# A change to a kernel

A Trainium2 kernel in raw Bass. Each change is traced through the code before it is run; then its result is given, and at the end why.

## The inputs

From the reference program:

~~~python
kernel_name = 'mk_adj_seq_d1_adj_r2_2829be'
_drawn_inputs = setup_inputs
def setup_inputs(seed: int=0):
    np.random.seed(seed)
    _w = jnp.asarray
    def _rec_inputs():
        import jax
        import jax.numpy as jnp
        _gk = jax.random.key(seed)
        x = 7.22e-05 + 1 * jax.random.normal(jax.random.fold_in(_gk, 1), (8, 1024, 256), jnp.float32)
        _a = jax.random.bernoulli(jax.random.fold_in(_gk, 2), 0.00390625, (8, 1024, 1024))
        adj = _a.astype(jnp.int32)
        return (x, adj)
    x, adj = _rec_inputs()
    def _L0_gnn_setup():
        import jax, jax.numpy as jnp
        import numpy as np
        B, N, E, FF, L = (8, 1024, 256, 128, 2)
        LN_EPS = 1e-05
        SCALE = float(np.sqrt(FF))
        def layer_norm(x, g, b):
            m = jnp.mean(x, axis=-1, keepdims=True)
            v = jnp.mean(jnp.square(x - m), axis=-1, keepdims=True)
            return (x - m) * jax.lax.rsqrt(v + LN_EPS) * g + b
        key = jax.random.key(seed)
        ks = jax.random.split(key, 9)
        s = 0.02
        node_fts = jax.random.normal(ks[0], (B, N, E), jnp.float32)
        rel_edges = jax.random.randint(ks[1], (B, N, N), 0, 2, jnp.int32)
        Wq = jax.random.normal(ks[2], (L, FF, E), jnp.float32) * s
        bq = jnp.zeros((L, FF), jnp.float32)
        Wk = jax.random.normal(ks[3], (L, FF, E), jnp.float32) * s
        bk = jnp.zeros((L, FF), jnp.float32)
        Wc = jax.random.normal(ks[4], (L, E, E), jnp.float32) * s
        ln_g = jnp.ones((L, E), jnp.float32)
        ln_b = jnp.zeros((L, E), jnp.float32)
        return {'node_fts': node_fts, 'rel_edges': rel_edges, 'Wq': Wq, 'bq': bq, 'Wk': Wk, 'bk': bk, 'Wc': Wc, 'ln_g': ln_g, 'ln_b': ln_b}
    _L0_gnn_all = _L0_gnn_setup()
    _L0_gnn_in = {k: v for k, v in _L0_gnn_all.items() if k in ('Wq', 'bq', 'Wk', 'bk', 'Wc', 'ln_g', 'ln_b')}
    del _L0_gnn_all
    return {'x': x, 'adj': adj, 'L0_gnn_Wq': _L0_gnn_in['Wq'], 'L0_gnn_bq': _L0_gnn_in['bq'], 'L0_gnn_Wk': _L0_gnn_in['Wk'], 'L0_gnn_bk': _L0_gnn_in['bk'], 'L0_gnn_Wc': _L0_gnn_in['Wc'], 'L0_gnn_ln_g': _L0_gnn_in['ln_g'], 'L0_gnn_ln_b': _L0_gnn_in['ln_b']}
def setup_inputs(seed=0):
    import zlib
    import numpy as np
    out = dict(_drawn_inputs(seed))
    spreads = {'L0_gnn_bq': (0.0, 0.8),
     'L0_gnn_bk': (0.0, 0.8),
     'L0_gnn_ln_g': (1.0, 0.2),
     'L0_gnn_ln_b': (0.0, 0.1)}
    factors = {'L0_gnn_Wq': 2.953, 'L0_gnn_Wk': 2.811}
    for name, (base, spread) in spreads.items():
        noise = np.random.default_rng([zlib.crc32(name.encode()), seed]).standard_normal(out[name].shape)
        drawn = base * np.exp(spread * noise) if base else spread * noise
        out[name] = jnp.asarray(drawn.astype(out[name].dtype))
    for name, factor in factors.items():
        out[name] = (out[name] * factor).astype(out[name].dtype)
    return out
~~~

## The kernel

This version passes the check below. Parts that the changes do not touch are left out, as marked.

~~~python
import concourse.bass as bass
from concourse import mybir
from contextlib import ExitStack
def gnn_kernel(nc, x, adj, wq, bq, wk, bk, wc, ln_g, ln_b, out):
    fp32 = mybir.dt.float32
    fp32r = mybir.dt.float32r
    bf16 = mybir.dt.bfloat16
    fp16 = mybir.dt.float16
    int32 = mybir.dt.int32
    ALU = mybir.AluOpType
    ACT = mybir.ActivationFunctionType
    AX = mybir.AxisListType
    P = 128
    NG, N, D = x.shape
    L, F, _ = wq.shape
    TILES = N // P
    DT = D // P
    PAIRS = NG // 2
    HALF = N // 2
    BANK = 512
    STAGES = 2 * L
    STEPS = STAGES * TILES
    EPS = 1e-5
    PENALTY = -2.0 ** 64
    SCALE = float(F) ** 0.5
    NO_EDGE = -PENALTY / SCALE / 2
    SCHEDULE = [[("z", 2, 0), ("xT", 0, 1)], [("z", 3, 0), ("xT", 1, 1)], [("q", 0, 1)], [("k", 0, 1), ("xT", 2, 1)],
                [("z", 0, 1)], [("z", 1, 1), ("xT", 3, 1)], [("k", 1, 1)], [("q", 1, 1)]]
    AHEAD = [("wqk", 0), ("xT", 0), ("xT", 1), ("xT", 2), ("xT", 3), ("q", 0), ("k", 0), ("k", 1), ("q", 1)]
    BEHIND = [("reach", 0), ("wc", 0), ("z", 0), ("z", 1)]
    FIRST_SCHEDULE = [[], [("z", 2, 0), ("z", 3, 0)], [("peak", 1, 0), ("wqk", 1, 0), ("wc", 1, 0)],
                      [("xT", 0, 1), ("xT", 1, 1)], [("xT", 2, 1), ("xT", 3, 1)], [("q", 0, 1), ("k", 0, 1)],
                      [("z", 0, 1), ("z", 1, 1)], [("k", 1, 1), ("q", 1, 1)]]
    PEAKS = {2: ("peak", 0, 0), 4: ("peak", 1, 0)}
    FIRST_Q = AHEAD.index(("q", 0))
    FIRST_GROUPS = len(AHEAD + BEHIND)
    WIDE = FIRST_GROUPS + sum(map(len, FIRST_SCHEDULE[:3]))
    WARM_UP = 7
    ADJ_RING = 4
    FIRST_ADJ = 8
    RING = 4
    LAG = 3
    UP = 2.0 ** 15
    EXPONENT = 0x7F800000
    ONE_BIT = 2.0 ** 23
    LEAST_WEIGHT = 2.0 ** -20
    LEAST_REACH = 2.0 ** -12
    HALF_UP = 13
    SHIFT = 14
    PRODUCT = 2.0 ** -SHIFT
    LATE_NORMS = 4
    NORM_REACH = float(D) ** 0.5
# ... lines 53 to 56 left out
    with ctx:
        def sb(name, shape, dt=fp32):
            return ctx.enter_context(nc.sbuf_tensor(name, shape, dt))
        def pb(name, shape):
            return ctx.enter_context(nc.psum_tensor(name, shape, fp32))
        def sem(name):
            return ctx.enter_context(nc.semaphore(name))
        def split(name, shape):
            return sb(name + "_high", shape, fp16), sb(name + "_low", shape, fp16)
        ident = sb("ident", [P, P])
        b_sb = sb("b_sb", [P, 2, L])
        gain = sb("gain", [P, L, D])
        shift = sb("shift", [P, L, D])
        minus_half = sb("minus_half", [P, 1])
        eps = sb("eps", [P, 1])
        table_loaded = sb("table_loaded", [P, 1])
        wqk = [split(f"wqk{k}", [P, 2, DT * F]) for k in range(L)]
        wcT = [split(f"wcT{k}", [P, DT, D]) for k in range(L)]
        nodes = [sb(f"nodes{s}", [P, TILES, D]) for s in range(4)]
# ... lines 76 to 88 left out
        wqk_in = landing[2][:, :].rearrange("p (l m d) -> p l m d", l=L, m=2)
        wc_in = landing[3][:, :].rearrange("p (l a d) -> p l a d", l=L, a=DT)
        late_probs = adj_in[:, 0, :].bitcast(fp32)
        peaks = sb("peaks", [P, NG, TILES // 2])
        peak = sb("peak", [P, NG])
        sums = sb("sums", [P, 2 * L])
        b_sum = sb("b_sum", [P, L])
        reach = sb("reach", [P, 2 * L])
# ... lines 97 to 131 left out
        scores_ps = pb("scores_ps", [P, N])
# ... lines 133 to 135 left out
        wqk_arrived = [sem(f"wqk_arrived{k}") for k in range(L)]
        wc_arrived = sem("wc_arrived")
        biases_in = sem("biases_in")
        vectors_in = sem("vectors_in")
        constants = sem("constants")
        x_in = [[sem(f"x_in{s}{j}") for j in range(TILES // 2)] for s in range(4)]
        stored = [[sem(f"stored{s}{j}") for j in range(TILES // 2)] for s in range(4)]
        adj_arrived = [sem(f"adj_arrived{r}") for r in range(FIRST_ADJ)]
        penalties = sem("penalties")
# ... lines 145 to 154 left out
        peaks_made = sem("peaks_made")
# ... lines 156 to 165 left out
        b_sums_made = sem("b_sums_made")
# ... lines 167 to 199 left out
        def node_set(p, s):
            return (p + s // STAGES) % 2 * 2 + s % 2
        def scale_of(p, s):
            return 2 * (p + s // STAGES) + s % 2 if s % STAGES < 2 else NG
        def scale_round(i):
            return {0: 0, 1: 1, NG: 2}.get(i, i // 2 + 2)
        def x_scaled_at(i):
            return 4 * scale_round(i) + 3
        def scaled_at(i):
            return scale_round(i) + 1
        FIRST_PEAK = TILES + 2
        def peaks_in(p, last, g):
            if p == 0 and g < 2:
                return [(1, 2 * g + i) for i in range(2)]
            i = g - FIRST_PEAK
            return [(2 * (p + 1) + i % 2, i // 2)] if 0 <= i < TILES and not last else []
        EARLY = TILES
        def make_penalty(engine, wait_ge, p, n, made):
            if n < 2 * TILES:
                r, loads = n % FIRST_ADJ, n // FIRST_ADJ + 1
            else:
                r, loads = n % ADJ_RING, 2 + 4 * p + (n - 2 * TILES) // ADJ_RING + 1
            wait_ge(adj_arrived[r], 16 * loads)
            engine.tensor_scalar(penalty[n // TILES % 2][:, n % TILES, :], adj_slot[r], 0.0, PENALTY,
                                 ALU.is_equal, ALU.mult).then_inc(made, 1)
        def bank(n):
            return (proj_ps + ctx_ps)[n % 4] if n < WIDE else proj_ps[n % 2]
        def bank_free(n):
            return n - 3 if n < WIDE else n - 1
        def bank_as(n, kind):
            ps = bank(n)[:, :]
            return ps if kind in ("q", "k") else ps.rearrange("p (a c) -> p a c", a=2)
# ... lines 232 to 239 left out
        def groups_of(last, g):
            s, t = g // TILES, g % TILES
            made = stage_groups(last, s)
            first = [(kind, j, 0, len(AHEAD) + i) for i, (kind, j) in enumerate(BEHIND)] if g == 0 else []
            return first + [(kind, j, on, groups_ahead(last, s) + made.index((kind, j, on)))
                            for kind, j, on in scheduled(last, s, t)]
        PAIR_GROUPS = sum(len(stage_groups(False, s)) for s in range(1, STAGES + 1))
        PRODUCTS_DONE = [4 * i for i in range(3)] + [12 + 5 * i for i in range(PAIRS - 1)]
        W_UP_MADE = (3, 9)
        W_DONE = (6, 13)
        SPREAD = ("peak", "reach")
# ... lines 251 to 260 left out
        AHEAD_GROUPS = [(kind, j, 0, i) for i, (kind, j) in enumerate(AHEAD)]
# ... lines 262 to 266 left out
        FIRST = range(TILES)
        BODY = range(TILES, STEPS + TILES)
        LATE = STEPS - 1
        def tile_of(last, u):
            return {LATE - 1: LATE, LATE: LATE - 1}.get(u, u) if last else u
        def exists(p, last, u):
            return u >= 0 and not (last and u >= STEPS)
# ... lines 274 to 279 left out
        def _(sp):
            def load_adj(graph, t, r):
                sp.dma_start(adj_slot[r], adj_v[graph, t]).then_inc(adj_arrived[r], 16)
            def load_x(p, side, j):
                into = node_set(p, side)
                sp.dma_start(nodes[into][:, 2 * j:2 * j + 2, :], x_v[2 * p + side, j]).then_inc(x_in[into][j], 16)
# ... lines 286 to 294 left out
            def step(p, last, g):
                s, t = g // TILES, g % TILES
                pair = [(side, (g - TILES * (2 + side) - 7) // 2) for side in range(2)
                        if (g - TILES * (2 + side) - 7) % 2 == 0
                        and 0 <= g - TILES * (2 + side) - 7 < TILES]
                for side, j in pair:
                    made = node_set(p, side)
                    if last and side == 1 and j == TILES // 2 - 1:
                        for i, a in enumerate((1, 0)):
                            sp.wait_ge(last_tiles_made, LATE_NORMS - 1 + i)
                            sp.dma_start(out_v[p * 2 + side, j][:, a, :],
                                         nodes[made][:, 2 * j + a, :]).then_inc(stored[made][j], 16)
                        continue
                    by_pool = TILES * (2 + side) + 2 * j + 2
                    if last and by_pool > STEPS - LATE_NORMS:
                        sp.wait_ge(last_tiles_made, by_pool - (STEPS - LATE_NORMS))
                        by_pool = STEPS - LATE_NORMS
                    sp.wait_ge(nodes_made, p * STEPS + by_pool)
                    sp.dma_start(out_v[p * 2 + side, j],
                                 nodes[made][:, 2 * j:2 * j + 2, :]).then_inc(stored[made][j], 16)
                if exists(p, last, g - 1) and not (last and g - 1 == LATE):
                    transpose(p, g - 1)
                if s == 4 and not last and t < ADJ_RING:
                    sp.wait_ge(penalties, p * 16 + (24 + t + 1 - EARLY))
                    load_adj(p * 2 + 3, ADJ_RING + t, t)
                if s == 1 and not last and t < ADJ_RING:
                    sp.wait_ge(penalties, p * 16 + (16 - EARLY))
                    sp.wait_ge(early_penalties, EARLY)
                    load_adj(p * 2 + 2, t, t)
                if s == 1 and not last and t < TILES // 2:
                    for side in range(2):
                        if p > 0:
                            sp.wait_ge(stored[node_set(p + 1, side)][t], 16 * ((p + 1) // 2))
                        load_x(p + 1, side, t)
                if s == 3 and not last:
                    sp.wait_ge(penalties, p * 16 + (16 + t + 1 - EARLY))
                    load_adj(p * 2 + (2 if t < ADJ_RING else 3), (ADJ_RING + t) % TILES, t % ADJ_RING)
            def load_wqk(layer):
                for m, w in enumerate((wq, wk)):
                    sp.dma_start(wqk_in[:, layer, m, :], w[layer]).then_inc(wqk_arrived[layer], 16)
            load_wqk(0)
            for j in range(TILES // 2):
                load_x(0, 0, j)
            for layer in range(L):
                sp.dma_start(wc_in[:, layer], wc[layer].rearrange("(a p) d -> p a d", p=P)).then_inc(wc_arrived, 16)
            for layer in range(1, L):
                load_wqk(layer)
            for t in range(ADJ_RING):
                load_adj(0, t, t)
            for j in range(TILES // 2):
                load_x(0, 1, j)
            for t in range(ADJ_RING, FIRST_ADJ):
                load_adj(0, t, t)
            for g in FIRST:
                for n in range(2 * g - 2, 2 * g):
                    if 0 <= n < FIRST_ADJ:
                        sp.wait_ge((early_penalties, penalties)[n % 2], n // 2 + 1)
                        load_adj(1, n, n)
                step(0, False, g)
# ... lines 354 to 361 left out
        def _(pool):
            nc.gpsimd.memset(ident[:, :], 0.0).then_inc(constants, 1)
            pool.wait_ge(constants, 1)
            nc.gpsimd.affine_select(out=ident[:, :], in_=ident[:, :], compare_op=ALU.not_equal, fill=1.0,
                                    base=0, pattern=[[-1, P]], channel_multiplier=1).then_inc(constants, 1)
            nc.gpsimd.memset(minus_half[:, :], -0.5).then_inc(constants, 1)
            nc.gpsimd.memset(eps[:, :], EPS).then_inc(constants, 1)
            with nc.allow_non_contiguous_dma(reason="a few bias values, once"):
                for m, b in enumerate((bq, bk)):
                    pool.dma_start(b_sb[:, m, :], b.rearrange("l f -> f l")).then_inc(biases_in, 16)
            def scale_products(i, count, layer):
                cols, done = slice(i, i + count), PRODUCTS_DONE[scale_round(i)]
                pool.wait_ge(scale_step, 4 * scale_round(i) + 4)
                pool.wait_ge(weight_step, W_DONE[layer])
                nc.gpsimd.tensor_tensor(qk_up[:, cols], x_up[:, cols],
                                        w_qk_up[:, layer:layer + 1].to_broadcast([P, count]),
                                        ALU.mult).then_inc(product_step, 1)
                nc.gpsimd.tensor_tensor(qk_down[:, cols], x_down[:, cols],
                                        w_qk_down[:, layer:layer + 1].to_broadcast([P, count]),
                                        ALU.mult).then_inc(product_step, 1)
                pool.wait_ge(biases_in, 32)
                pool.wait_ge(product_step, done + 2)
                nc.gpsimd.tensor_tensor(exp_scale[:, cols], qk_down[:, cols], qk_down[:, cols],
                                        ALU.mult).then_inc(product_step, 1)
                for a in range(i, i + count):
                    nc.gpsimd.tensor_tensor(b_up[:, a, :], b_sb[:, :, layer], qk_up[:, a:a + 1].to_broadcast([P, 2]),
                                            ALU.mult).then_inc(product_step, 1)
                pool.wait_ge(product_step, done + 3 + count)
                nc.gpsimd.tensor_scalar(minus_scale[:, cols], exp_scale[:, cols], -1.0, 0.0,
                                        ALU.mult, ALU.add).then_inc(qk_scaled, 1)
            def z_products(i, count, layer):
                cols = slice(i, i + count)
                nc.gpsimd.tensor_tensor(z_down[:, cols], x_down[:, cols],
                                        w_c_down[:, layer:layer + 1].to_broadcast([P, count]),
                                        ALU.mult).then_inc(z_scaled, 1)
            scale_products(0, 1, 0)
            for n in range(0, 2 * TILES, 2):
                make_penalty(nc.gpsimd, pool.wait_ge, 0, n, early_penalties)
                if n == TILES - 2:
                    scale_products(1, 1, 0)
                    pool.wait_ge(weight_step, W_DONE[1])
                    pool.wait_ge(z_scaled, 1)
                    z_products(1, 1, 0)
                if n == TILES:
                    scale_products(NG, 1, 1)
                    z_products(NG, 1, 1)
                if n == 0:
                    for v_sb, v in ((gain, ln_g), (shift, ln_b)):
                        pool.dma_start(v_sb[:, :, :], v[None, :, :].to_broadcast([P, L, D])).then_inc(vectors_in, 16)
            pool.wait_ge(vectors_in, 32)
            pool.wait_ge(constants, 4)
            def norm(p, u):
                s, t = u // TILES, u % TILES
                layer, r = s // 2, u % RING
                done = p * (STEPS * 5) + 5 * u
                pool.wait_ge(moments_made, p * STEPS + (u + 1))
                nc.gpsimd.tensor_tensor(var_eps[:, :], moments[:, r, 1:2], eps[:, :],
                                        ALU.add).then_inc(norm_step, 1)
# ... lines 420 to 441 left out
            for i in range(LATE_NORMS):
# ... lines 443 to 445 left out
                nc.gpsimd.tensor_tensor(last_var_eps[:, i:i + 1], moments[:, r, 1:2], eps[:, :],
                                        ALU.add).then_inc(last_var_made, 1)
                pool.wait_ge(last_var_made, i + 1)
                nc.gpsimd.tensor_tensor(last_rstd[:, i:i + 1], last_var_eps[:, i:i + 1], minus_half[:, :],
                                        ALU.pow).then_inc(last_rstd_made, 1)
        @block.scalar
        def _(act):
            act.wait_ge(constants, 2)
            nc.scalar.activation(table_loaded[:, :], ident[:, 0:1], ACT.Exp)
            def projections(p, groups):
                for kind, j, s, n in groups:
                    if kind in SPREAD:
                        continue
                    act.wait_ge(proj_made, p * PAIR_GROUPS + (n + 1))
                    high, i = dest(kind, j, s, 0), scale_of(p, s)
                    if kind in ("q", "k"):
                        m, whole = ("q", "k").index(kind), p * STAGES * 4 + wholes_before(s, kind, j)
                        act.wait_ge(qk_scaled, scaled_at(i))
                        nc.scalar.activation(bank_as(n, kind), bank_as(n, kind), ACT.Identity, scale=PRODUCT,
                                             bias=b_up[:, i, m:m + 1]).then_inc(whole_made, 1)
                        act.wait_ge(whole_made, whole + 1)
                        nc.scalar.activation(high, bank_as(n, kind), ACT.Identity).then_inc(proj_high, 1)
                    elif kind == "z":
                        nc.scalar.activation(high, bank_as(n, kind), ACT.Identity, scale=PRODUCT).then_inc(proj_high, 1)
                    elif kind == "xT":
                        act.wait_ge(scale_step, x_scaled_at(i))
                        nc.scalar.activation(high, bank_as(n, kind), ACT.Identity,
                                             scale=x_up[:, i:i + 1]).then_inc(proj_high, 1)
                    else:
                        c = j if kind == "wqk" else L + j
                        act.wait_ge(weight_step, W_UP_MADE[c > 0])
                        nc.scalar.activation(high, bank_as(n, kind), ACT.Identity,
                                             scale=w_up[:, c:c + 1]).then_inc(proj_high, 1)
            def step(p, last, g):
                if p > 0 or g > 0:
                    projections(p, groups_of(last, g))
                if exists(p, last, g):
                    r = g % RING
                    act.wait_ge(masked, p * STEPS + (g + 1))
                    if p == 0 and g == 0:
                        act.wait_ge(tops_made, 1)
                    late = last and g == LATE
                    if g > 0 and not late:
                        act.wait_ge(lows16_made, p * STEPS + g)
                    i = scale_of(p, g // TILES)
                    act.wait_ge(qk_scaled, scaled_at(i))
                    nc.scalar.activation(exp_bias[:, r:r + 1], neg_max[:, r:r + 1], ACT.Identity,
                                         scale=exp_scale[:, i:i + 1]).then_inc(bias_ready, 1)
                    act.wait_ge(bias_ready, p * STEPS + (g + 1))
                    nc.scalar.activation(late_probs if late else probs_ps[:, :], masked_scores[:, :], ACT.Exp,
                                         bias=exp_bias[:, r:r + 1], scale=minus_scale[:, i:i + 1],
                                         accum_out=row_sum[:, r:r + 1]).then_inc(probs_made, 1)
                if p == 0 and g == 0:
                    projections(p, groups_of(last, g))
                if last and g == LATE:
                    act.wait_ge(ctx_made, p * STEPS + (g - RING + 1))
                    for h in range(2):
                        act.wait_ge(late_turned, h + 1)
                        nc.scalar.activation(late_part(0, h), late_bank(h), ACT.Identity,
                                             scale=UP).then_inc(late_highs, 1)
                elif exists(p, last, g):
                    act.wait_ge(probs_made, p * STEPS + (g + 1))
                    if g >= 2:
                        act.wait_ge(transposed[(g - 2) % RING], 16 * ((p * STEPS + g - 2) // RING + 1))
                    nc.scalar.activation(halves16[g % 2][:, 0, :], probs_ps[:, :], ACT.Identity,
                                         scale=UP).then_inc(highs16_made, 1)
            projections(0, AHEAD_GROUPS)
            for g in FIRST:
                step(0, False, g)
            for p in range(PAIRS):
# ... lines 516 to 518 left out
        def _(dve):
            def projections(p, last, groups):
                for kind, j, s, n in groups:
                    if kind == "reach":
                        dve.wait_ge(proj_made, p * PAIR_GROUPS + (n + 1))
                        nc.vector.tensor_reduce(out=reach[:, 1:2 * L],
                                                in_=bank(n)[:, 0:(2 * L - 1) * P].rearrange("p (a c) -> p a c", c=P),
                                                axis=AX.X, op=ALU.max).then_inc(proj_split, 1)
                        dve.wait_ge(proj_split, p * PAIR_GROUPS + (n + 1))
                        weight_scale(1, 1, 2 * L)
                        reach_floor(1)
                        dve.wait_ge(weight_step, W_DONE[1])
                        dve.wait_ge(scale_step, 4)
                        nc.vector.tensor_tensor(z_down[:, 0:1], x_down[:, 0:1], w_c_down[:, 0:1],
                                                ALU.mult).then_inc(z_scaled, 1)
                        continue
                    if kind == "peak":
                        graph = graph_of(p, s, j)
                        dve.wait_ge(proj_made, p * PAIR_GROUPS + (n + 1))
                        nc.vector.tensor_reduce(out=bound[:, graph:graph + 1], in_=bank(n)[:, 0:P], axis=AX.X,
                                                op=ALU.max).then_inc(proj_split, 1)
                        if j == 1:
                            dve.wait_ge(proj_split, p * PAIR_GROUPS + (n + 1))
                            first = graph_of(p, s, 0) if s > 0 else graph
                            graph_scale(first, graph - first + 1)
                        continue
                    dve.wait_ge(proj_high, highs_with(p, last, s, n))
                    high, low = dest(kind, j, s, 0), dest(kind, j, s, 1)
                    if kind in ("q", "k"):
                        nc.vector.tensor_tensor(low, bank_as(n, kind), high, ALU.subtract).then_inc(proj_split, 1)
                        continue
                    if kind == "z":
                        up = PRODUCT
                    elif kind == "xT":
                        i = scale_of(p, s)
                        dve.wait_ge(scale_step, x_scaled_at(i))
                        up = x_up[:, i:i + 1]
                    else:
                        c = j if kind == "wqk" else L + j
                        dve.wait_ge(weight_step, W_UP_MADE[c > 0])
                        up = w_up[:, c:c + 1]
                    nc.vector.scalar_tensor_tensor(out=low, in0=bank_as(n, kind), scalar=up, in1=high,
                                                   op0=ALU.mult, op1=ALU.subtract).then_inc(proj_split, 1)
            def chunk_peak(graph, j):
                held = node_set(graph // 2, graph % 2)
                dve.wait_ge(x_in[held][j], 16 * (graph // 4 + 1))
                nc.vector.tensor_reduce(out=peaks[:, graph, j:j + 1],
                                        in_=nodes[held][:, 2 * j:2 * j + 2, :].rearrange("p a d -> p (a d)"),
                                        axis=AX.X, op=ALU.max, apply_absolute_value=True).then_inc(peaks_made, 1)
            def graph_peak(graph):
                dve.wait_ge(peaks_made, TILES // 2 * (graph + 1) if graph < 2 else TILES * (graph // 2 + 1))
                nc.vector.tensor_reduce(out=peak[:, graph:graph + 1], in_=peaks[:, graph, :], axis=AX.X,
                                        op=ALU.max).then_inc(peak_made, 1)
            def weight_scale(nth, first, last_col):
                cols, done = slice(first, last_col), W_DONE[0] * nth
                nc.vector.tensor_single_scalar(reach[:, cols], reach[:, cols], LEAST_WEIGHT,
                                               ALU.max).then_inc(weight_step, 1)
                dve.wait_ge(weight_step, done + 1)
                nc.vector.tensor_single_scalar(reach_exponent[:, cols], reach[:, cols].bitcast(int32), EXPONENT,
                                               ALU.bitwise_and).then_inc(weight_step, 1)
                dve.wait_ge(weight_step, done + 2)
                nc.vector.tensor_scalar(w_up[:, cols].bitcast(int32), reach_exponent[:, cols], -1.0,
                                        (254 + HALF_UP) * ONE_BIT, ALU.mult, ALU.add).then_inc(weight_step, 1)
                qk = slice(nth, nth + 1)
                nc.vector.reciprocal(inverse_reach[:, qk], reach[:, qk]).then_inc(weight_step, 1)
                nc.vector.tensor_scalar(w_qk_up[:, qk].bitcast(int32), reach_exponent[:, qk], -1.0,
                                        (254 + HALF_UP - SHIFT) * ONE_BIT, ALU.mult, ALU.add).then_inc(weight_step, 1)
                nc.vector.tensor_scalar(w_qk_down[:, qk].bitcast(int32), reach_exponent[:, qk], 1.0,
                                        (SHIFT - HALF_UP) * ONE_BIT, ALU.mult, ALU.add).then_inc(weight_step, 1)
                if nth == 1:
                    nc.vector.tensor_scalar(w_c_down[:, :].bitcast(int32), reach_exponent[:, L:2 * L], 1.0,
                                            (SHIFT - HALF_UP - 15) * ONE_BIT, ALU.mult, ALU.add
                                            ).then_inc(weight_step, 1)
            def reach_floor(layer):
                dve.wait_ge(b_tops_made, 1)
                dve.wait_ge(weight_step, W_DONE[0] * layer + 4)
                nc.vector.tensor_scalar(floor[:, layer:layer + 1], b_top[:, layer:layer + 1], LEAST_REACH,
                                        inverse_reach[:, layer:layer + 1], ALU.max, ALU.mult).then_inc(floors_made, 1)
# ... lines 597 to 637 left out
            def step(p, last, g):
# ... lines 639 to 664 left out
                    nc.vector.scalar_tensor_tensor(out=halves16[r][:, 1, :], in0=probs_ps[:, :], scalar=UP,
                                                   in1=halves16[r][:, 0, :],
                                                   op0=ALU.mult, op1=ALU.subtract).then_inc(lows16_made, 1)
                projections(p, last, groups_of(last, g))
                if exists(p, last, v):
                    r = v % RING
                    dve.wait_ge(probs_made, p * STEPS + (v + 1))
# ... lines 672 to 694 left out
                    dve.wait_ge(y_made, p * STEPS + (u + 1))
                    nc.vector.bn_stats(stats[:, r, :], y[:, r, :]).then_inc(stats_made, 1)
                if s == 0:
                    make_penalty(nc.vector, dve.wait_ge, p, 2 * t + 1, penalties)
                if s in (3, 4) and not last:
                    make_penalty(nc.vector, dve.wait_ge, p, 2 * TILES + TILES * (s - 3) + t, penalties)
                if exists(p, last, u):
                    r = tile_of(last, u) % RING
# ... lines 703 to 707 left out
                    last_centre(p, u)
                if last and u == STEPS - 1:
                    last_norm(p, u)
                for graph, j in peaks_in(p, last, g):
                    chunk_peak(graph, j)
                if p == 0 and g == 1:
                    graph_peak(1)
                if g == FIRST_PEAK + TILES - 1 and not last:
                    for side in range(2):
                        graph_peak(2 * (p + 1) + side)
                if p == 0 and g == 4:
                    layer_scale()
            dve.wait_ge(wqk_arrived[0], 32)
            nc.vector.tensor_reduce(out=sums[:, 0:1], in_=wqk_in[:, 0], axis=AX.XY, op=ALU.add,
                                    apply_absolute_value=True).then_inc(sums_made, 1)
            dve.wait_ge(weights_spread, 1)
            nc.vector.tensor_reduce(out=reach[:, 0:1], in_=probs_ps[:, 0:P], axis=AX.X,
                                    op=ALU.max).then_inc(reach_made, 1)
            dve.wait_ge(reach_made, 1)
            weight_scale(0, 0, 1)
            for j in range(2):
                chunk_peak(0, j)
            projections(0, False, AHEAD_GROUPS[:1])
            chunk_peak(0, 2)
            dve.wait_ge(biases_in, 32)
            nc.vector.tensor_reduce(out=b_sum[:, :], in_=b_sb[:, :, :].rearrange("p m l -> p l m"), axis=AX.X,
                                    op=ALU.add, apply_absolute_value=True).then_inc(b_sums_made, 1)
            chunk_peak(0, 3)
            graph_peak(0)
            dve.wait_ge(b_sums_spread, 1)
            nc.vector.tensor_reduce(out=b_top[:, :],
                                    in_=probs_ps[:, BANK:BANK + L * P].rearrange("p (a c) -> p a c", c=P),
                                    axis=AX.X, op=ALU.max).then_inc(b_tops_made, 1)
            reach_floor(0)
            dve.wait_ge(x_spread, 1)
            nc.vector.tensor_reduce(out=top[:, :], in_=probs_ps[:, 0:P], axis=AX.X, op=ALU.max).then_inc(tops_made, 1)
            dve.wait_ge(tops_made, 1)
            x_scale(0, 1, top[:, 0:1], 0)
            projections(0, False, AHEAD_GROUPS[1:FIRST_Q])
            dve.wait_ge(wc_arrived, 16 * L)
            nc.vector.tensor_reduce(out=sums[:, L:2 * L], in_=wc_in, axis=AX.XY, op=ALU.add,
                                    apply_absolute_value=True).then_inc(sums_made, 1)
            projections(0, False, AHEAD_GROUPS[FIRST_Q:FIRST_Q + 2])
            dve.wait_ge(wqk_arrived[1], 32)
# ... lines 752 to 760 left out
        def _(pe):
# ... lines 762 to 768 left out
            def projection(p, last, kind, j, s, n):
                layer = s // 2 % L
                free = bank_free(n)
                if kind in ("q", "k"):
                    free = max(free, split_with(last, "xT", 2 * j + 1, s))
                if kind == "z":
                    free = max(free, split_with(last, "xT", j, s))
                if s == 0 and kind in ("q", "z"):
                    free = max(free, split_with(last, "wqk" if kind == "q" else "wc", 0, 0))
                if free > 0:
                    pe.wait_ge(proj_split, p * PAIR_GROUPS + free)
                if kind in ("wqk", "wc"):
                    if kind == "wqk":
                        pe.wait_ge(wqk_arrived[j], 32)
                    else:
                        pe.wait_ge(wc_arrived, 16 * L)
                    for a in range(2):
                        for d in range(DT):
                            src = wqk_in[:, j, a, d * P:(d + 1) * P] if kind == "wqk" else \
                                wc_in[:, j, a, d * P:(d + 1) * P]
                            at = (a * DT + d) * P if kind == "wqk" else d * D + a * P
                            done = nc.tensor.transpose(bank(n)[:, at:at + P], src, ident[:, :])
                elif kind == "xT":
                    held = node_set(p, s)
                    if layer == 0:
                        pe.wait_ge(x_in[held][j], 16 * ((p + s // STAGES) // 2 + 1))
                    else:
                        pe.wait_ge(nodes_made, p * STEPS + (TILES * (s - 2) + 2 * j + 2))
                    for a in range(2):
                        for d in range(DT):
                            done = nc.tensor.transpose(bank_as(n, kind)[:, d, a * P:(a + 1) * P],
                                                       nodes[held][:, 2 * j + a, d * P:(d + 1) * P], ident[:, :])
                elif kind == "z":
                    high_low_w = wcT[layer]
                    for a in range(2):
                        c = (2 * j + a) * P
                        done = product(bank(n)[:, a * D:(a + 1) * D],
                                       [pair for d in range(DT)
                                        for pair in three([part[:, d, c:c + P] for part in xT],
                                                          [part[:, d, :] for part in high_low_w])])
                else:
                    m = 0 if kind == "q" else 1
                    done = product(bank(n)[:, :],
                                   [pair for d in range(DT)
                                    for pair in three([part[:, m, d * F:(d + 1) * F] for part in wqk[layer]],
                                                      [part[:, d, HALF * j:HALF * (j + 1)] for part in xT])])
                done.then_inc(proj_made, 1)
            def spread_reach(ps, at, reaches, made):
                for a, reached in enumerate(reaches):
                    done = nc.tensor.transpose(ps[:, at + a * P:at + (a + 1) * P], reached.to_broadcast([P, P]),
                                               ident[:, :])
                done.then_inc(made, 1)
# ... lines 821 to 826 left out
            def step(p, last, g):
# ... lines 828 to 867 left out
                if exists(p, last, u):
# ... lines 869 to 877 left out
                    for i in range(TILES):
# ... lines 879 to 883 left out
                        done = nc.tensor.matmul(ps, low, zz[:, i, 0, :], start=False, stop=i == TILES - 1)
                    done.then_inc(ctx_made, 1)
            pe.wait_ge(constants, 2)
            for _ in range(WARM_UP):
                nc.tensor.matmul(scores_ps[:, 0:P], ident[:, :], ident[:, :], start=True, stop=True)
            pe.wait_ge(sums_made, 1)
            spread_reach(probs_ps, 0, [sums[:, 0:1]], weights_spread)
            for group in AHEAD_GROUPS[:FIRST_Q]:
                projection(0, False, *group)
            pe.wait_ge(b_sums_made, 1)
            spread_reach(probs_ps, BANK, [b_sum[:, layer:layer + 1] for layer in range(L)], b_sums_spread)
            pe.wait_ge(peak_made, 1)
            pe.wait_ge(reach_made, 1)
            spread_reach(probs_ps, 0, [peak[:, 0:1]], x_spread)
            for group in AHEAD_GROUPS[FIRST_Q:]:
                projection(0, False, *group)
            for g in FIRST:
                step(0, False, g)
# ... lines 902 to 904 left out
_INS = ['x', 'adj', 'L0_gnn_Wq', 'L0_gnn_bq', 'L0_gnn_Wk', 'L0_gnn_bk', 'L0_gnn_Wc', 'L0_gnn_ln_g', 'L0_gnn_ln_b']
def kernel(**inputs):
# ... lines 907 to 912 left out
    for name in _INS:
        a = _np.ascontiguousarray(inputs[name])
        arrays[f"in_{name}"] = a
        args.append(nc.dram_tensor(f"in_{name}", a.shape, _mybir.dt.from_np(a.dtype), kind="ExternalInput").ap())
    args.append(nc.dram_tensor("out_0", inputs["x"].shape, _mybir.dt.float32, kind="ExternalOutput").ap())
# ... lines 918 to 921 left out
~~~

## The check

Each version is built for the chip and then run in the instruction-level simulator with its race detector on. The run must end, and the outputs must be finite and agree with the reference within bounds. A version can fail by a data race, a semaphore race, a deadlock, NaN or inf, wrong values, a read of memory that it has not written, or a refusal by the build. The simulator fills memory that was never written with NaN and refuses most reads of bytes that still belong to an earlier tile.

## Change 1, to the kernel above

~~~diff
--- before.py
+++ after.py
@@ -27,8 +27,9 @@
     SCHEDULE = [[("z", 2, 0), ("xT", 0, 1)], [("z", 3, 0), ("xT", 1, 1)], [("q", 0, 1)], [("k", 0, 1), ("xT", 2, 1)],
                 [("z", 0, 1)], [("z", 1, 1), ("xT", 3, 1)], [("k", 1, 1)], [("q", 1, 1)]]
     AHEAD = [("wqk", 0), ("xT", 0), ("xT", 1), ("xT", 2), ("xT", 3), ("q", 0), ("k", 0), ("k", 1), ("q", 1)]
-    BEHIND = [("reach", 0), ("wc", 0), ("z", 0), ("z", 1)]
-    FIRST_SCHEDULE = [[], [("z", 2, 0), ("z", 3, 0)], [("peak", 1, 0), ("wqk", 1, 0), ("wc", 1, 0)],
+    BEHIND = [("reach", 0), ("wc", 0)]
+    FIRST_SCHEDULE = [[], [("z", 0, 0), ("z", 1, 0), ("peak", 1, 0)],
+                      [("z", 2, 0), ("z", 3, 0), ("wqk", 1, 0), ("wc", 1, 0)],
                       [("xT", 0, 1), ("xT", 1, 1)], [("xT", 2, 1), ("xT", 3, 1)], [("q", 0, 1), ("k", 0, 1)],
                       [("z", 0, 1), ("z", 1, 1)], [("k", 1, 1), ("q", 1, 1)]]
     PEAKS = {2: ("peak", 0, 0), 4: ("peak", 1, 0)}
@@ -36,6 +37,7 @@
     FIRST_GROUPS = len(AHEAD + BEHIND)
     WIDE = FIRST_GROUPS + sum(map(len, FIRST_SCHEDULE[:3]))
     WARM_UP = 7
+    KEEP_WARM = (6, 12)
     ADJ_RING = 4
     FIRST_ADJ = 8
     RING = 4
@@ -64,6 +66,7 @@
         def split(name, shape):
             return sb(name + "_high", shape, fp16), sb(name + "_low", shape, fp16)
         ident = sb("ident", [P, P])
+        b_rows = sb("b_rows", [2 * L, F])
         b_sb = sb("b_sb", [P, 2, L])
         gain = sb("gain", [P, L, D])
         shift = sb("shift", [P, L, D])
@@ -89,6 +92,7 @@
         wqk_in = landing[2][:, :].rearrange("p (l m d) -> p l m d", l=L, m=2)
         wc_in = landing[3][:, :].rearrange("p (l a d) -> p l a d", l=L, a=DT)
         late_probs = adj_in[:, 0, :].bitcast(fp32)
+        magnitudes = sb("magnitudes", [P, 2 * D], fp16)
         peaks = sb("peaks", [P, NG, TILES // 2])
         peak = sb("peak", [P, NG])
         sums = sb("sums", [P, 2 * L])
@@ -136,6 +140,9 @@
         wqk_arrived = [sem(f"wqk_arrived{k}") for k in range(L)]
         wc_arrived = sem("wc_arrived")
         biases_in = sem("biases_in")
+        biases_turned = sem("biases_turned")
+        biases_laid = sem("biases_laid")
+        later_peaks_made = sem("later_peaks_made")
         vectors_in = sem("vectors_in")
         constants = sem("constants")
         x_in = [[sem(f"x_in{s}{j}") for j in range(TILES // 2)] for s in range(4)]
@@ -209,11 +216,12 @@
             return scale_round(i) + 1
         FIRST_PEAK = TILES + 2
         def peaks_in(p, last, g):
-            if p == 0 and g < 2:
-                return [(1, 2 * g + i) for i in range(2)]
+            if p == 0 and g == 0:
+                return [(1, 2 + i) for i in range(2)]
             i = g - FIRST_PEAK
             return [(2 * (p + 1) + i % 2, i // 2)] if 0 <= i < TILES and not last else []
-        EARLY = TILES
+        EARLY_BY_POOL = 2 * TILES - 4
+        EARLY = EARLY_BY_POOL // 2
         def make_penalty(engine, wait_ge, p, n, made):
             if n < 2 * TILES:
                 r, loads = n % FIRST_ADJ, n // FIRST_ADJ + 1
@@ -329,20 +337,14 @@
                 if s == 3 and not last:
                     sp.wait_ge(penalties, p * 16 + (16 + t + 1 - EARLY))
                     load_adj(p * 2 + (2 if t < ADJ_RING else 3), (ADJ_RING + t) % TILES, t % ADJ_RING)
-            def load_wqk(layer):
-                for m, w in enumerate((wq, wk)):
-                    sp.dma_start(wqk_in[:, layer, m, :], w[layer]).then_inc(wqk_arrived[layer], 16)
-            load_wqk(0)
             for j in range(TILES // 2):
                 load_x(0, 0, j)
-            for layer in range(L):
-                sp.dma_start(wc_in[:, layer], wc[layer].rearrange("(a p) d -> p a d", p=P)).then_inc(wc_arrived, 16)
-            for layer in range(1, L):
-                load_wqk(layer)
-            for t in range(ADJ_RING):
+            for t in range(2):
                 load_adj(0, t, t)
             for j in range(TILES // 2):
                 load_x(0, 1, j)
+            for t in range(2, ADJ_RING):
+                load_adj(0, t, t)
             for t in range(ADJ_RING, FIRST_ADJ):
                 load_adj(0, t, t)
             for g in FIRST:
@@ -366,9 +368,6 @@
                                     base=0, pattern=[[-1, P]], channel_multiplier=1).then_inc(constants, 1)
             nc.gpsimd.memset(minus_half[:, :], -0.5).then_inc(constants, 1)
             nc.gpsimd.memset(eps[:, :], EPS).then_inc(constants, 1)
-            with nc.allow_non_contiguous_dma(reason="a few bias values, once"):
-                for m, b in enumerate((bq, bk)):
-                    pool.dma_start(b_sb[:, m, :], b.rearrange("l f -> f l")).then_inc(biases_in, 16)
             def scale_products(i, count, layer):
                 cols, done = slice(i, i + count), PRODUCTS_DONE[scale_round(i)]
                 pool.wait_ge(scale_step, 4 * scale_round(i) + 4)
@@ -379,7 +378,7 @@
                 nc.gpsimd.tensor_tensor(qk_down[:, cols], x_down[:, cols],
                                         w_qk_down[:, layer:layer + 1].to_broadcast([P, count]),
                                         ALU.mult).then_inc(product_step, 1)
-                pool.wait_ge(biases_in, 32)
+                pool.wait_ge(biases_laid, 1)
                 pool.wait_ge(product_step, done + 2)
                 nc.gpsimd.tensor_tensor(exp_scale[:, cols], qk_down[:, cols], qk_down[:, cols],
                                         ALU.mult).then_inc(product_step, 1)
@@ -395,19 +394,18 @@
                                         w_c_down[:, layer:layer + 1].to_broadcast([P, count]),
                                         ALU.mult).then_inc(z_scaled, 1)
             scale_products(0, 1, 0)
-            for n in range(0, 2 * TILES, 2):
+            for n in range(0, EARLY_BY_POOL, 2):
                 make_penalty(nc.gpsimd, pool.wait_ge, 0, n, early_penalties)
                 if n == TILES - 2:
                     scale_products(1, 1, 0)
                     pool.wait_ge(weight_step, W_DONE[1])
                     pool.wait_ge(z_scaled, 1)
                     z_products(1, 1, 0)
-                if n == TILES:
-                    scale_products(NG, 1, 1)
-                    z_products(NG, 1, 1)
                 if n == 0:
                     for v_sb, v in ((gain, ln_g), (shift, ln_b)):
                         pool.dma_start(v_sb[:, :, :], v[None, :, :].to_broadcast([P, L, D])).then_inc(vectors_in, 16)
+            scale_products(NG, 1, 1)
+            z_products(NG, 1, 1)
             pool.wait_ge(vectors_in, 32)
             pool.wait_ge(constants, 4)
             def norm(p, u):
@@ -450,6 +448,16 @@
                                         ALU.pow).then_inc(last_rstd_made, 1)
         @block.scalar
         def _(act):
+            def load_wqk(layer):
+                for m, w in enumerate((wq, wk)):
+                    act.dma_start(wqk_in[:, layer, m, :], w[layer]).then_inc(wqk_arrived[layer], 16)
+            load_wqk(0)
+            for m, b in enumerate((bq, bk)):
+                act.dma_start(b_rows[m * L:(m + 1) * L, :], b).then_inc(biases_in, 16)
+            for layer in range(L):
+                act.dma_start(wc_in[:, layer], wc[layer].rearrange("(a p) d -> p a d", p=P)).then_inc(wc_arrived, 16)
+            for layer in range(1, L):
+                load_wqk(layer)
             act.wait_ge(constants, 2)
             nc.scalar.activation(table_loaded[:, :], ident[:, 0:1], ACT.Exp)
             def projections(p, groups):
@@ -476,6 +484,11 @@
                         act.wait_ge(weight_step, W_UP_MADE[c > 0])
                         nc.scalar.activation(high, bank_as(n, kind), ACT.Identity,
                                              scale=w_up[:, c:c + 1]).then_inc(proj_high, 1)
+            def chunk_peak(graph, j):
+                held = node_set(graph // 2, graph % 2)
+                act.wait_ge(x_in[held][j], 16 * (graph // 4 + 1))
+                nc.scalar.activation(magnitudes[:, :], nodes[held][:, 2 * j:2 * j + 2, :].rearrange("p a d -> p (a d)"),
+                                     ACT.Abs, accum_out=peaks[:, graph, j:j + 1]).then_inc(later_peaks_made, 1)
             def step(p, last, g):
                 if p > 0 or g > 0:
                     projections(p, groups_of(last, g))
@@ -509,7 +522,15 @@
                         act.wait_ge(transposed[(g - 2) % RING], 16 * ((p * STEPS + g - 2) // RING + 1))
                     nc.scalar.activation(halves16[g % 2][:, 0, :], probs_ps[:, :], ACT.Identity,
                                          scale=UP).then_inc(highs16_made, 1)
-            projections(0, AHEAD_GROUPS)
+                for graph, j in peaks_in(p, last, g):
+                    chunk_peak(graph, j)
+            act.wait_ge(biases_turned, 1)
+            nc.scalar.activation(b_sb[:, :, :], scores_ps[:, 0:2 * L].rearrange("p (m l) -> p m l", l=L),
+                                 ACT.Identity).then_inc(biases_laid, 1)
+            projections(0, AHEAD_GROUPS[:FIRST_Q])
+            for j in range(2):
+                chunk_peak(1, j)
+            projections(0, AHEAD_GROUPS[FIRST_Q:])
             for g in FIRST:
                 step(0, False, g)
             for p in range(PAIRS):
@@ -559,14 +580,16 @@
                         up = w_up[:, c:c + 1]
                     nc.vector.scalar_tensor_tensor(out=low, in0=bank_as(n, kind), scalar=up, in1=high,
                                                    op0=ALU.mult, op1=ALU.subtract).then_inc(proj_split, 1)
-            def chunk_peak(graph, j):
-                held = node_set(graph // 2, graph % 2)
-                dve.wait_ge(x_in[held][j], 16 * (graph // 4 + 1))
-                nc.vector.tensor_reduce(out=peaks[:, graph, j:j + 1],
-                                        in_=nodes[held][:, 2 * j:2 * j + 2, :].rearrange("p a d -> p (a d)"),
+            def chunk_peak(j):
+                dve.wait_ge(x_in[0][j], 16)
+                nc.vector.tensor_reduce(out=peaks[:, 0, j:j + 1],
+                                        in_=nodes[0][:, 2 * j:2 * j + 2, :].rearrange("p a d -> p (a d)"),
                                         axis=AX.X, op=ALU.max, apply_absolute_value=True).then_inc(peaks_made, 1)
             def graph_peak(graph):
-                dve.wait_ge(peaks_made, TILES // 2 * (graph + 1) if graph < 2 else TILES * (graph // 2 + 1))
+                if graph == 0:
+                    dve.wait_ge(peaks_made, TILES // 2)
+                else:
+                    dve.wait_ge(later_peaks_made, TILES // 2 if graph == 1 else TILES * (graph // 2) + TILES // 2)
                 nc.vector.tensor_reduce(out=peak[:, graph:graph + 1], in_=peaks[:, graph, :], axis=AX.X,
                                         op=ALU.max).then_inc(peak_made, 1)
             def weight_scale(nth, first, last_col):
@@ -665,6 +688,8 @@
                     nc.vector.scalar_tensor_tensor(out=halves16[r][:, 1, :], in0=probs_ps[:, :], scalar=UP,
                                                    in1=halves16[r][:, 0, :],
                                                    op0=ALU.mult, op1=ALU.subtract).then_inc(lows16_made, 1)
+                if p == 0 and g == 1:
+                    graph_peak(1)
                 projections(p, last, groups_of(last, g))
                 if exists(p, last, v):
                     r = v % RING
@@ -695,7 +720,8 @@
                     dve.wait_ge(y_made, p * STEPS + (u + 1))
                     nc.vector.bn_stats(stats[:, r, :], y[:, r, :]).then_inc(stats_made, 1)
                 if s == 0:
-                    make_penalty(nc.vector, dve.wait_ge, p, 2 * t + 1, penalties)
+                    for n in [2 * t + 1] if 2 * t < EARLY_BY_POOL else [2 * t, 2 * t + 1]:
+                        make_penalty(nc.vector, dve.wait_ge, p, n, penalties)
                 if s in (3, 4) and not last:
                     make_penalty(nc.vector, dve.wait_ge, p, 2 * TILES + TILES * (s - 3) + t, penalties)
                 if exists(p, last, u):
@@ -708,14 +734,10 @@
                     last_centre(p, u)
                 if last and u == STEPS - 1:
                     last_norm(p, u)
-                for graph, j in peaks_in(p, last, g):
-                    chunk_peak(graph, j)
-                if p == 0 and g == 1:
-                    graph_peak(1)
-                if g == FIRST_PEAK + TILES - 1 and not last:
+                if g == FIRST_PEAK + TILES and not last:
                     for side in range(2):
                         graph_peak(2 * (p + 1) + side)
-                if p == 0 and g == 4:
+                if p == 0 and g == 5:
                     layer_scale()
             dve.wait_ge(wqk_arrived[0], 32)
             nc.vector.tensor_reduce(out=sums[:, 0:1], in_=wqk_in[:, 0], axis=AX.XY, op=ALU.add,
@@ -725,20 +747,20 @@
                                     op=ALU.max).then_inc(reach_made, 1)
             dve.wait_ge(reach_made, 1)
             weight_scale(0, 0, 1)
-            for j in range(2):
-                chunk_peak(0, j)
+            chunk_peak(0)
+            dve.wait_ge(biases_turned, 1)
+            nc.vector.tensor_reduce(out=b_sum[:, :], in_=scores_ps[:, 0:2 * L].rearrange("p (m l) -> p l m", l=L),
+                                    axis=AX.X, op=ALU.add, apply_absolute_value=True).then_inc(b_sums_made, 1)
+            chunk_peak(1)
             projections(0, False, AHEAD_GROUPS[:1])
-            chunk_peak(0, 2)
-            dve.wait_ge(biases_in, 32)
-            nc.vector.tensor_reduce(out=b_sum[:, :], in_=b_sb[:, :, :].rearrange("p m l -> p l m"), axis=AX.X,
-                                    op=ALU.add, apply_absolute_value=True).then_inc(b_sums_made, 1)
-            chunk_peak(0, 3)
-            graph_peak(0)
+            chunk_peak(2)
             dve.wait_ge(b_sums_spread, 1)
             nc.vector.tensor_reduce(out=b_top[:, :],
                                     in_=probs_ps[:, BANK:BANK + L * P].rearrange("p (a c) -> p a c", c=P),
                                     axis=AX.X, op=ALU.max).then_inc(b_tops_made, 1)
             reach_floor(0)
+            chunk_peak(3)
+            graph_peak(0)
             dve.wait_ge(x_spread, 1)
             nc.vector.tensor_reduce(out=top[:, :], in_=probs_ps[:, 0:P], axis=AX.X, op=ALU.max).then_inc(tops_made, 1)
             dve.wait_ge(tops_made, 1)
@@ -886,15 +908,26 @@
             pe.wait_ge(constants, 2)
             for _ in range(WARM_UP):
                 nc.tensor.matmul(scores_ps[:, 0:P], ident[:, :], ident[:, :], start=True, stop=True)
+            def keep_warm(count):
+                for _ in range(count):
+                    nc.tensor.matmul(scores_ps[:, BANK:BANK + P], ident[:, :], ident[:, :], start=True, stop=True)
+            projection(0, False, *AHEAD_GROUPS[0])
             pe.wait_ge(sums_made, 1)
             spread_reach(probs_ps, 0, [sums[:, 0:1]], weights_spread)
-            for group in AHEAD_GROUPS[:FIRST_Q]:
-                projection(0, False, *group)
+            projection(0, False, *AHEAD_GROUPS[1])
+            pe.wait_ge(biases_in, 32)
+            nc.tensor.transpose(scores_ps[:, 0:2 * L], b_rows[:, :], ident[0:2 * L, 0:2 * L]).then_inc(biases_turned, 1)
+            projection(0, False, *AHEAD_GROUPS[2])
             pe.wait_ge(b_sums_made, 1)
             spread_reach(probs_ps, BANK, [b_sum[:, layer:layer + 1] for layer in range(L)], b_sums_spread)
+            keep_warm(KEEP_WARM[0])
+            for group in AHEAD_GROUPS[3:FIRST_Q]:
+                projection(0, False, *group)
             pe.wait_ge(peak_made, 1)
             pe.wait_ge(reach_made, 1)
             spread_reach(probs_ps, 0, [peak[:, 0:1]], x_spread)
+            keep_warm(KEEP_WARM[1])
+            pe.wait_ge(biases_laid, 1)
             for group in AHEAD_GROUPS[FIRST_Q:]:
                 projection(0, False, *group)
             for g in FIRST:
~~~

### Trace

1. The diff in order.
- Schedule: z 0 and z 1 move from `BEHIND` to g=1, peak 1 moves from g=2 to g=1, and z 2 and z 3 move to g=2.
- `KEEP_WARM`, `b_rows` [4,128], `magnitudes` [128,512] fp16 and three semaphores are new.
- `peaks_in` starts graph 1 at chunk 2. `EARLY_BY_POOL` is 12 and `EARLY` is 6.
- SP keeps the x and adj loads. ACT's queue takes the weights and the bias rows.
- Pool loses the bias DMA, waits on `biases_laid`, and makes 6 penalties before `scale_products(NG, 1, 1)`.
- ACT copies turned biases to `b_sb` and does the later chunk peaks with Abs and `accum_out`.
- DVE: graph 1's peak goes before its projections at g=1. The later graph peaks move from the end of g=17 to the end of g=18, `layer_scale` moves to g=5, and the prelude is reordered.
- PE: bias transpose, warm matmuls on scores bank 1, and a reordered prelude.

2. Group numbers. The old count was 9+4=13, with `WIDE` = 13+0+2+3 = 18. The new one is 9+2=11, with `WIDE` = 11+0+3+4 = 18. z 0 is 11, z 1 is 12, peak 13, z 2 14, z 3 15, wqk 16, wc 17. The bank rotation and its handover at 18 are unchanged.

3. Biases. The two DMAs fill rows 0:2 and 2:4 of `b_rows`. `pe.wait_ge(biases_in, 32)` is their full total, so sharing one semaphore is harmless. The transpose takes [4,128] with a [4,4] identity into `scores_ps[:, 0:4]`, fp32 throughout. Column m*L+l matches `"p (m l) -> p m l"`. Pool reads `b_sb` behind `biases_laid`. PE passes both `b_sums_made` and `biases_laid` before step 0 can rewrite scores bank 0, and `keep_warm` writes columns 512:640, which is bank 1.

4. Can ACT and DVE collide on scores bank 0? Both wait only for `biases_turned >= 1` and then read the same bank. The Trainium skill's PSUM page counts a read against a read on one bank and quadrant as a collision when they coincide. ACT stands at its wait with little before it. DVE first runs two reduces, `weight_scale` and a 512-element `chunk_peak(0)`. Nothing printed orders the pair. Overlap in time looks unlikely, yet this stays a possible B.

5. Prelude cycle? PE does group 0, the weight spread, group 1, the bias turn and group 2, none needing `proj_split` (free is at most -1). ACT's bias copy precedes its group 0. DVE's group 0 needs ACT's high, which needs `weight_step` 3, already made. DVE then needs `b_sums_spread`, which PE issues after group 2. Group 4 needs `proj_split >= 1`, made by then. `x_spread` needs `peak_made`, made after chunk 3. The prelude completes.

6. Penalty counts. Pool makes n=0,2,4,6,8,10, six in all. DVE makes 1,3,5,7,9,11 at t=0..5, then 12,13 at t=6 and 14,15 at t=7, ten in all. SP's `16 - EARLY` = 10 and `early_penalties` 6 match. For s=3, t=0 it waits 11, the first of that stage. SP's loads for n up to 7 still alternate producers correctly. Slot 4's second load, needed by n=12, is issued at g=3, well before DVE's g=6. The mask's own wait for penalties 12 and 14 is in the left-out lines of DVE's `step`; if it still expects Pool's seventh, it would hang, but that is not shown.

7. What do the Abs peaks contain? The Trainium skill's activation-table page says the accumulator output adds results along the free dimension, so `peaks` holds a sum of 512 magnitudes, near 400, where a maximum near 4.5 stood. A sum bounds the maximum. The power-of-two scale shrinks by about 2^6. A value near 1 then lands in the tens, and its low fp16 half, near 2^-6, remains normal. Overflow is not brought nearer and precision holds, though `graph_scale` is not printed. `magnitudes` is scratch and never read; its repeated writes come from one engine whose queue is strict FIFO.

8. Peak 1 in the first pair. ACT makes chunks 0 and 1 in its prelude and chunks 2 and 3 at the end of step 0, giving `later_peaks_made` 4. DVE's `graph_peak(1)` waits for 4 at g=1 and stands before `projections`, where peak group 13 waits for PE. The order closes: the producer of `peak` precedes the DVE wait on its spread.

9. Counts for later pairs. ACT makes one chunk per step for i=0..7, g=10..17, so the total reaches 4+8=12 after g=17. `graph_peak(2)` and `graph_peak(3)` wait for 8*1+4=12. For p=1 the wait is 20, also met. The counts agree; the place of the call remains.

10. Where does the peak group of later pairs run? `scheduled` is left out, but printed lines bracket it. `("xT", 0, 1)` at t=0 of stage 3 (g=24) needs `scale_step` at `x_scaled_at(2)`, which only the DVE peak group with j=1 raises through `graph_scale`. The old producer ran at the end of g=17. So both peak groups lie between g=18 and g=24, in stage 2, and `PEAKS = {2: ("peak", 0, 0), 4: ("peak", 1, 0)}` reads as t=2 and t=4: g=18 and g=20. The old first pair had the same tightness: `graph_peak(1)` at the end of g=1, the group at g=2.

11. Run g=18 with that reading. DVE enters `projections(p, last, groups_of(last, 18))` and meets peak 0, where `dve.wait_ge(proj_made, ...)` needs PE's spread of graph 2's peak. PE needs `peak[:, 2]`, whose only writer is `graph_peak(2)`. That call now stands under `if g == FIRST_PEAK + TILES`, which is 8+2+8=18, at the end of the same DVE step, after the wait. PE's guard on `peak_made` is in left-out `peak_spread`; with it, DVE and PE wait on each other. Without it PE would read unwritten bytes.

12. `layer_scale` at g=5: Pool's NG products wait for it only after penalty 10, whose adj load does not depend on DVE's g=5. Scale NG is first used at g=8, so this closes.

13. Weighing. The read pair on scores bank 0 depends on timing. The hidden penalty wait is another possible hang. The strongest finding is `graph_peak` for the next pair moving behind the DVE projection group that appears to need it in step 18, on every schedule; it rests on reading the keys of `PEAKS` as steps of stage 2. The forecast is a hang. If that reading is wrong, the riskiest new access is the double read of `scores_ps`, ordered against its next write by `b_sums_made` and `biases_laid`.

Verdict before the run: it deadlocks (chance of passing: 40 in 100).

### Result

The version failed with a data race.

~~~text
PsumBankConflict: PSUM bank conflict (core 0): Activation READ(scores_ps) and the earlier DVE READ(scores_ps) both use PSUM bank 0, partitions 0-31, and nothing orders them: the earlier instruction is DVE instruction #10 and engine Activation is only synchronized with DVE instructions through #1.
Prior Instruction I-4060 : DVE TensorReduce wait:S[biases_turned]>=1 out=[dt.float32@b_sum_set:[[2, 128], [1, 2]]] in=[dt.float32@scores_ps_set:[[1024, 128], [1, 2], [2, 2]]] op=AluOpType.add axis=AxisListType.X apply_absolute_value=True  update:S[b_sums_made]++1
Current Instruction I-2182 : ACT Activation wait:S[biases_turned]>=1 out=[dt.float32@b_sb_set:[[4, 128], [1, 4]]] in=[dt.float32@scores_ps_set:[[1024, 128], [1, 4]], 0, 1, 0] func=ActivationFunctionType.Identity  update:S[biases_laid]++1
~~~

## Trying a fix

Step 4 found this: DVE's reduce into `b_sum` and ACT's copy into `b_sb` read `scores_ps` bank 0 behind `biases_turned` alone. DVE needs `biases_laid`; ACT's copy never needs that reduce. Step 11's likely hang is mended too: `graph_peak` goes ahead of step 18's `projections`.

~~~diff
--- before.py
+++ after.py
@@ -691,4 +691,7 @@
                 if p == 0 and g == 1:
                     graph_peak(1)
+                if g == FIRST_PEAK + TILES and not last:
+                    for side in range(2):
+                        graph_peak(2 * (p + 1) + side)
                 projections(p, last, groups_of(last, g))
                 if exists(p, last, v):
@@ -735,7 +738,4 @@
                 if last and u == STEPS - 1:
                     last_norm(p, u)
-                if g == FIRST_PEAK + TILES and not last:
-                    for side in range(2):
-                        graph_peak(2 * (p + 1) + side)
                 if p == 0 and g == 5:
                     layer_scale()
@@ -749,5 +749,5 @@
             weight_scale(0, 0, 1)
             chunk_peak(0)
-            dve.wait_ge(biases_turned, 1)
+            dve.wait_ge(biases_laid, 1)
             nc.vector.tensor_reduce(out=b_sum[:, :], in_=scores_ps[:, 0:2 * L].rearrange("p (m l) -> p l m", l=L),
                                     axis=AX.X, op=ALU.add, apply_absolute_value=True).then_inc(b_sums_made, 1)
~~~

ACT's copy waits only for PE's transpose, so DVE's wait on `biases_laid` closes no cycle and puts the two bank 0 reads in order. At g=18 ACT's twelfth count comes from the end of its step 17, the same distance as `graph_peak(1)` has at g=1, so the move should not hang. The left-out mask wait may still expect more than six `early_penalties`; that is the main remaining risk. Chance of passing: 77 in 100.

The patched version failed with a data race.

~~~text
RaceCondition: Single-core race (core 0)
WRITE(magnitudes) without proper synchronization with prior op WRITE(magnitudes) which is Activation instruction #16, but this WRITE is only synchronized with Activation instructions through #11.
Prior Instruction I-2199 : ACT Activation wait:S[x_in10]>=16 out=[dt.float16@magnitudes_set:[[512, 128], [1, 512]], dt.float32@peaks_set+4:[[32, 128], [1, 1]]] in=[dt.float32@nodes1_set:[[2048, 128], [1, 512]], 0, 1, 0] func=ActivationFunctionType.Abs  update:S[later_peaks_made]++1
Current Instruction I-2201 : ACT Activation wait:S[x_in11]>=16 out=[dt.float16@magnitudes_set:[[512, 128], [1, 512]], dt.float32@peaks_set+5:[[32, 128], [1, 1]]] in=[dt.float32@nodes1_set+512:[[2048, 128], [1, 512]], 0, 1, 0] func=ActivationFunctionType.Abs  update:S[later_peaks_made]++1
~~~

### A second try, on top of the first

The first fault is gone: no conflict on `scores_ps` is reported, and one it hid now shows. Both lines are ACT's Abs into `magnitudes`. The prior writes `peaks_set+4`, graph 1 chunk 0, and is ACT instruction #16; the current writes `peaks_set+5`, chunk 1. ACT is synchronized with itself only through #11, because `chunk_peak` waits for `x_in` alone and reuses one scratch tile. Step 7 took queue order as enough; the check wants a wait. Every later call has the same slip, so each call must wait for the count its predecessors made. For graph 1 that is `j`. Later calls run chunk by chunk over a pair's two graphs, so it is 4, plus 8 per earlier later pair, plus `2 * j + graph % 2`: 4 for graph 2's first chunk, 11 for graph 3's last, 12 for graph 4's first.

~~~diff
--- before.py
+++ after.py
@@ -488,4 +488,7 @@
                 held = node_set(graph // 2, graph % 2)
                 act.wait_ge(x_in[held][j], 16 * (graph // 4 + 1))
+                made = j if graph == 1 else TILES // 2 + TILES * (graph // 2 - 1) + 2 * j + graph % 2
+                if made > 0:
+                    act.wait_ge(later_peaks_made, made)
                 nc.scalar.activation(magnitudes[:, :], nodes[held][:, 2 * j:2 * j + 2, :].rearrange("p a d -> p (a d)"),
                                      ACT.Abs, accum_out=peaks[:, graph, j:j + 1]).then_inc(later_peaks_made, 1)
~~~

Each wait is for increments that ACT itself issued earlier, so it can add no cycle, and it orders every write of `magnitudes` after the one before. A wrong count would either hang or leave the race; recounted over g=0 and g=10 to 17 the formula meets each predecessor exactly. The left-out mask wait on `early_penalties`, and anything later in the run not yet reached, remain the risks. Chance of passing: 77 in 100.

The patched version passed the check.

The run confirms the patched version as a whole; it was not run on a chip. DVE's wait on `biases_laid` cures the bank conflict and gives up the overlap of the two bias reads. The new waits in `chunk_peak` matter only where two Abs writes follow each other with no wait on ACT's own work: chunks 0 and 1, and chunks 2 and 3, of graph 1. The second try said that every later call has the same slip, which is false: chunk 2, and the calls at g=10 to 17, already stand behind their step's wait on `probs_made`, which counts an ACT instruction issued after the previous Abs. No output depends on the order of these writes, since `magnitudes` is never read; the waits answer the check and change no result. Moving `graph_peak` was not run alone and rests on left-out `scheduled` lines, a guess. The feared hang on `early_penalties` did not occur.

## Why change 1 failed

Two engines on one PSUM bank and quadrant conflict even when both only read, as the Trainium skill's PSUM page says. A shared wait on the producer puts each reader after PE and neither after the other. Before the change `b_sb` came by DMA, so the biases never passed through PSUM.

A chip is at risk too: where the two reads coincide, the skill page measures `PSUM_COLLISION` and wrong data in readers. Whether they coincide on a chip was not run.

The second fault has its own rule: for the check, an ACT write over an earlier ACT write needs a wait that covers the earlier one's completion, for example by counting a later ACT compute instruction, or an explicit drain. Queue order alone does not supply it. Before the change there was no `magnitudes`, and DVE's `tensor_reduce` wrote a separate column of `peaks` for each chunk.

The trace in hindsight. Step 4 found the exact pair and wrote "Nothing printed orders the pair", then kept it only as a possible failure because "Overlap in time looks unlikely". The check asks only for missing order. Both engines are released by one semaphore in the prelude, before any `step`, so this was certain and met first. Step 13 therefore ranked it wrongly as timing-dependent, and cited `b_sums_made` and `biases_laid`, which order PE's next write but not the two reads.

Steps 10 and 11 forecast a hang from `graph_peak` standing after `projections(p, last, groups_of(last, g))` at g=18. Both failing runs stopped before that point, and the patched version had the calls moved, so the hang was never run. It stays likely and not shown, since the place of the peak group rests on left-out lines.

Step 7 closed the repeated writes of `magnitudes` on ACT's FIFO alone. The second run, with the bank conflict gone, failed on that pair. The tile is scratch that nothing reads, so no result was in danger; the check asks for the wait all the same. Steps 6 and 13 kept a hidden penalty wait as a possible hang, and the passing run rules it out.

To carry over. When a change gives a PSUM result a second reader on another engine, check for a wait between the two readers themselves. A shared wait on the producer leaves them unordered, and for this checker unlikely timing closes nothing. Nor, for this checker, does queue order alone close two ACT writes of one scratch tile; a wait that covers the first write does.
